# A change to a kernel

A Trainium2 kernel in raw Bass. Each change is traced through the code before it is run; then its result is given, and at the end why.

## The inputs

The reference program's inputs, by name, type and shape:

~~~text
x: float32 [16, 256, 256]
ctx_1024: float32 [16, 256, 256]
L0_xattn_igate_kernel: float32 [768, 8]
L0_xattn_igate_bias: float32 [8]
L0_xattn_fgate_kernel: float32 [768, 8]
L0_xattn_fgate_bias: float32 [8]
L0_xattn_outnorm_weight: float32 [8, 32]
L0_ffn_w12: float32 [8, 1024, 256]
L0_ffn_w3: float32 [8, 256, 512]
L0_ffn_gate_w: float32 [8, 256]
~~~

## The kernel

This version passes the check below. Parts that the changes do not touch are left out, as marked.

~~~python
from contextlib import ExitStack
import numpy as np
import concourse.bass as bass
from concourse import mybir
ALU = mybir.AluOpType
ACT = mybir.ActivationFunctionType
AX = mybir.AxisListType
F32 = mybir.dt.float32
F32R = mybir.dt.float32r
BF16 = mybir.dt.bfloat16
F16 = mybir.dt.float16
I32 = mybir.dt.int32
U32 = mybir.dt.uint32
P = 128
B, S, E = 16, 256, 256
NH, DH = 8, 32
NE, HID = 8, 512
TOPK = 2
NC = S // P
NK = E // P
HG = P // DH
NG = NH // HG
DV = DH + 1
# ... lines 24 to 26 left out
TILES = (N * TOPK + NE * (P - 1)) // P
# ... lines 28 to 34 left out
LN_EPS, HEAD_EPS, NORM_EPS = 1e-5, 1e-6, 1e-6
PARTS = 3
MASKED = -1e30
LARGEST = 1e12
# ... lines 39 to 44 stand in the diff
    eng.wait_ge(sem, value)
class Steps:
    def __init__(self, eng, sem, base):
        self.eng, self.sem, self.base, self.n = eng, sem, base, 0
    def then(self, ins):
        ins.then_inc(self.sem, 1)
# ... lines 51 to 58 stand in the diff
    x_t = x.rearrange("(b c p) e -> b p c e", c=NC, p=P)
    ctx_t = ctx.rearrange("(b c p) e -> b p c e", c=NC, p=P)
    ctxv_t = ctxv.rearrange("(b c p) e -> b p c e", c=NC, p=P)
    ctxT_t = ctxT.rearrange("(k p) (b s) -> b p k s", p=P, s=S)
    out_t = out[0:N, :].rearrange("(b c p) e -> b p c e", c=NC, p=P)
    table_t = table[0:N, 0:E].rearrange("(b c p) e -> b p c e", c=NC, p=P)
    with ExitStack() as stack:
        def sb(name, shape, dt=F32, on=None):
            return (on or stack).enter_context(nc.sbuf_tensor(name, shape, dt))
        def sem(name):
            return stack.enter_context(nc.semaphore(name))
        weighs = stack.enter_context(nc.psum_tensor("weighs", [P, 2, 512], F32))
        dots = stack.enter_context(nc.psum_tensor("dots", [P, 2, 512], F32))
        bank = [weighs[:, 0, :], weighs[:, 1, :], dots[:, 0, :], dots[:, 1, :]]
        bank += [stack.enter_context(nc.psum_tensor(f"bank{i}", [P, 512], F32)) for i in range(4, 8)]
        w12h = sb("w12h", [P, NE, NK, 2 * HID], F32R)
        w12l = sb("w12l", [P, NE, NK, 2 * HID], F32R)
        id_f = sb("id_f", [P, P])
# ... lines 77 to 83 left out
        early = ExitStack()
        cols = sb("cols", [P, 4, B * NH], on=early)
# ... lines 86 to 121 stand in the diff
        D, C = (sb(n, [P, 2, HG * P], on=m) for n in ("d", "c"))
        X = [sb(f"x3_{i}", [P, NC, NH, DH], on=m) for i in range(2)]
        TOT = [sb(f"tot{i}", [P, NC * NH, DV], on=m) for i in range(2)]
# ... lines 125 to 130 left out
        lnv3 = sb("lnv3", [P, NC], on=m)
# ... lines 132 to 137 stand in the diff
        r = ExitStack()
        SCN = NT * NE
# ... lines 140 to 154 left out
        fil, count, turns = rt("fil", TILES), rt("count", TILES), rt("turns", TILES)
# ... lines 156 to 170 left out
        def sems(*names):
            return tuple(sem(n) for n in names)
        def two(name):
# ... lines 174 to 192 stand in the diff
        vw_ready, kv_psum, kvb_ready, pv_group, inter_ready = sems(
            "vw_ready", "kv_psum", "kvb_ready", "pv_group", "inter_ready")
        o0_taken, o1_taken, post_steps, cen_ready, sq_ready = sems(
# ... lines 196 to 206 left out
        xg_in = [sem(f"xg_in_{i}") for i in range(NX)]
        xt_psum, xh_ready, xl_ready, up_ready, sg_ready, hd_ready = sems(
            "xt_psum", "xh_ready", "xl_ready", "up_ready", "sg_ready", "hd_ready")
# ... lines 210 to 223 stand in the diff
            with eng.Fori(2, B // 2 - 1) as it:
                step(it * 2, 0)
                step(it * 2 + 1, 1)
            for b in range(B - 2, B + 3):
                step(b, b % 2)
        def has(b, back):
            return not isinstance(b, int) or 0 <= b - back < B
        def expert_tiles(eng, step):
# ... lines 232 to 236 left out
            for x in range(NX):
                step(TILES // NX * NX + x, x)
        def stages(j):
# ... lines 240 to 279 stand in the diff
                sp.dma_start(gate_w[:], gateT.rearrange("p (k g) -> p k g", k=NK)).then_inc(late_consts, 16)
                sp.dma_start(tri[:], trib.rearrange("p (a q) -> p a q", a=2)).then_inc(late_consts, 16)
                sp.dma_start(onwb[:], onw.rearrange("p (h d) -> p h d", h=NH)).then_inc(late_consts, 16)
                sp.wait_ge(zero_rows, 1)
# ... lines 284 to 362 stand in the diff
                sp.wait_ge(row_out[i], 16 * (B // 2))
            sp.wait_ge(score_ready, B)
            sp.dma_start(floor16[:], floors).then_inc(slot_consts, 16)
# ... lines 366 to 372 stand in the diff
            sp.wait_ge(probs_ready, 1)
            sp.dma_start(table[0:N, E:ROW].rearrange("(t p) e -> p t e", p=P),
                         pw[:].rearrange("p (t e) -> p t e", e=NE)).then_inc(probs_out, 16)
            sp.wait_ge(w3_in, 16 * NE)
            sp.wait_ge(probs_out, 16)
            def order(j, o):
                at = sp.value_load(clear[0:1, bass.ds(j, 1)], min_val=16, max_val=16 * TILES)
# ... lines 380 to 393 left out
        def _(act):
            def power(out_, log_, in_, column, counter, n, ready):
# ... lines 396 to 405 stand in the diff
                    act.wait_ge(ln1_steps, K1 * (b + 1))
                    power(rs1[x][:], lnv1[x][:], mv1[x][:, :, 1], 0, ln1_log, b + 1, ln1_rstd)
# ... lines 408 to 452 stand in the diff
                    act.wait_ge(e_ready, k + 1)
                    wait(act, c_ready, k - 1)
                    nc.scalar.activation(D[:, r_, :], weighs[:, r_, :], ACT.Exp).then_inc(d_ready, 1)
            def step(b, i):
# ... lines 457 to 492 left out
                if has(b, 2):
                    act.wait_ge(nb_ready, b - 1)
                    for c in range(NC):
# ... lines 496 to 509 stand in the diff
                i, o = x % 2, 1 - x % 2
# ... lines 511 to 538 left out
            nc.scalar.copy(XH[0][:].rearrange("p k s -> p (k s)"), bank[4][:, 0:E]).then_inc(xh_ready, 1)
            weigh(0, 0)
            expert_tiles(act, expert)
# ... lines 542 to 551 stand in the diff
                for c in range(NC):
                    v.bn_stats(st_[:, c, :], rows_[:, c]).then_inc(counter, 1)
                dve.wait_ge(counter, K1 * b + NC)
# ... lines 555 to 557 left out
            def stage1(b, x):
                if has(b, 0):
                    dve.wait_ge(x1_in[x], 4 * (b - x) + 16)
                    statistics(ln1_steps, b, X1[x], st1[x], mv1[x])
                if has(b, 1):
                    a_, y, o = b - 1, (x - 1) % 4, 1 - x % 2
                    dve.wait_ge(ln1_rstd, a_ + 1)
                    wait(dve, qT_psum, a_ - 1)
                    for c in range(NC):
# ... lines 567 to 595 stand in the diff
                return t[:].rearrange("p (t e) -> p t e", e=NE)
            def top2(lo, hi):
# ... lines 598 to 615 left out
            def step(b, i):
                pb, lb, o = b - 1, b - 2, 1 - i
                post, late = has(b, 1), has(b, 2)
                st = Steps(dve, post_steps, K3 * pb)
# ... lines 620 to 625 stand in the diff
# ... lines 626 to 640 left out
                if post:
# ... lines 642 to 647 left out
                    v.tensor_tensor(tot_[:, NH:, :], tot_[:, NH:, :],
                                    bank[5][:, 0:NH * DV].rearrange("p (h d) -> p h d", h=NH),
# ... lines 650 to 655 stand in the diff
                    sums = tot_[:, :, DH]
                    v.scalar_tensor_tensor(wabs[:], sums, -1.0, sums, ALU.mult, ALU.max)
# ... lines 658 to 669 left out
                if post:
                    dve.wait_ge(sq_ready, b)
                    st.then(v.tensor_reduce(var[:], X2N[o][:].rearrange("p c (h d) -> p (c h) d", h=NH), AX.X, ALU.add))
                    v.scalar_tensor_tensor(z[:], var[:], 1.0 / DH, least[:], ALU.mult, ALU.add).then_inc(z_ready, 1)
                    assert st.n == K3, st.n
# ... lines 675 to 680 stand in the diff
                    top2(0, EARLY)
                if has(b, 3):
# ... lines 683 to 763 left out
            def low(j, i):
                dve.wait_ge(xh_ready, j + 1)
                wait(dve, up_ready, 2 * (j - 1))
                v.tensor_tensor(XL[i][:].rearrange("p k s -> p (k s)"), bank[4][:, 0:E],
                                XH[i][:].bitcast(F32).rearrange("p k s -> p (k s)"),
                                ALU.subtract).then_inc(xl_ready, 1)
# ... lines 770 to 797 left out
            dve.wait_ge(w3_in, 16 * NE)
            dve.wait_ge(tables, 1)
            expert_tiles(dve, expert)
# ... lines 801 to 837 stand in the diff
# ... lines 838 to 841 left out
            def step(b, i):
                pb, o = b - 2, 1 - i
                if has(b, 2) and not (isinstance(b, int) and b == B + 1):
                    parts_ = [TOT[i][:, c * NH:(c + 1) * NH, 0:DH] for c in range(NC)]
                    pool.wait_ge(sc_ready, pb + 1)
                    for c in range(NC):
                        ins = q.tensor_tensor(parts_[c], parts_[c], sc[:, c * NH:(c + 1) * NH].unsqueeze(2)
                                              .broadcast_to([P, NH, DH]), ALU.mult).then_inc(mix_steps, 1)
                    for c in range(NC):
                        pool.wait_ge(mix_steps, 2 * NC * pb + c + 1)
                        if c == NC - 1:
                            pool.sem_inc(y_done, 1)
                        q.tensor_tensor(parts_[c], parts_[c], onwb[:], ALU.mult).then_inc(mix_steps, 1)
                    pool.wait_ge(inx[i], 8 * (pb - i) + 16)
                    for c in range(NC):
                        pool.wait_ge(mix_steps, 2 * NC * pb + NC + c + 1)
# ... lines 858 to 870 stand in the diff
# ... lines 871 to 874 left out
            def add(j):
# ... lines 876 to 896 left out
        def _(pe):
# ... lines 898 to 908 left out
            def gates(b, x):
                pe.wait_ge(qT_ready, b + 1)
                pe.wait_ge(ct1_in[x], 4 * (b - x) + 16)
                wait(pe, gates_ready, b - 1)
# ... lines 913 to 934 stand in the diff
                if c == 0:
                    pe.wait_ge(in3[i], loaded(b, i, LOADS3))
                for r_ in range(2):
                    k = (b * NC + c) * 2 + r_
                    wait(pe, d_ready, k - 1)
                    for a_ in range(2):
                        at = c * P + a_ * HALF
# ... lines 942 to 947 left out
            def scores_(b, i, c):
                wait(pe, c_ready, (b * NC + c) * 2)
# ... lines 950 to 956 stand in the diff
            def values(b, i, c):
# ... lines 958 to 963 left out
                for h in range(NH):
                    hg, j = h // HG, h % HG
# ... lines 966 to 971 left out
            def step(b, i):
# ... lines 973 to 982 left out
                if late:
# ... lines 984 to 986 left out
                    for n in range(NC * NK):
# ... lines 988 to 1002 stand in the diff
# ... lines 1003 to 1005 left out
                    for c in range(NC):
                        at = NH * DV + c * NE
# ... lines 1008 to 1011 left out
                if has(b + 1, 0):
                    exponents(b + 1, o, 0)
# ... lines 1014 to 1020 stand in the diff
# ... lines 1021 to 1033 left out
            def expert(j, x):
# ... lines 1035 to 1060 left out
                if down:
# ... lines 1062 to 1069 left out
                    for k in range(KH):
# ... lines 1071 to 1076 stand in the diff
def kernel(x, ctx_1024, L0_xattn_igate_kernel, L0_xattn_igate_bias, L0_xattn_fgate_kernel,
# ... lines 1078 to 1084 left out
        fb=L0_xattn_fgate_bias, onw=L0_xattn_outnorm_weight, w12=L0_ffn_w12, w3=L0_ffn_w3,
# ... lines 1086 to 1097 left out
    ins = {
        "x": a["x"].reshape(N, E),
        "ctx": ctx2,
        "ctxv": np.concatenate([ctx2.reshape(N, NH, DH), np.ones((N, NH, 1), np.float32)], axis=2).reshape(N, NH * DV),
        "ctxT": ctx2.T,
        "gkq": gk[0], "gkk": gk[1], "gkv": gk[2],
# ... lines 1104 to 1129 left out
~~~

## The check

Each version is built for the chip and then run in the instruction-level simulator with its race detector on. The run must end, and the outputs must be finite and agree with the reference within bounds. A version can fail by a data race, a semaphore race, a deadlock, NaN or inf, wrong values, a read of memory that it has not written, or a refusal by the build. The simulator fills memory that was never written with NaN and refuses most reads of bytes that still belong to an earlier tile. The race detector takes semaphore waits and drains, with what follows from them, as order. Queue order serves between TensorE's matmuls and transposes, except in the row-tile case below; on another engine it does not order a compute instruction's write after an earlier compute instruction's read, whatever the distance. It also counts as data races, when nothing orders them, two engines on one PSUM bank and 32-partition quadrant, reads included; two matmuls from different row tiles of one tiling mode into one bank and quadrant; and two Pool instructions in which different Q7 cores both read or both write the same 16 partitions, the cores being counted from each operand's start partition. A wait on an engine's compute instruction covers its earlier compute instructions. Most reads of SBUF or PSUM bytes last written under another tensor's name are refused, padding included.

## Change 1, to the kernel above

~~~diff
--- before.py
+++ after.py
@@ -39,6 +39,11 @@
 HALF = P // 2
 GROWS = PARTS * (NH + 1)
 MROWS = GROWS + HALF + 1
+LEAD = 4
+AHEAD = slice(P - LEAD * NH, P)
+REST = slice(0, P - LEAD * NH)
+PIECES = NE * NK * 2
+KEPT = PIECES - B
 def wait(eng, sem, value):
     if isinstance(value, int) and value <= 0:
         return
@@ -51,8 +56,6 @@
         self.n += 1
         self.eng.wait_ge(self.sem, self.base + self.n)
 def build(nc, x, ctx, ctxv, ctxT, gkq, gkk, gkv, ibias, fbias, onw, w12T, w3T, gateT, ident, lgc, rmc, trib, iota, iota16, codes, floors, spares, out):
-    qT_dram = nc.dram_tensor("qT_scratch", (B, P, NG, S), F32).ap()
-    gate_dram = nc.dram_tensor("gate_scratch", (B, 2 * NH, S), F32).ap()
     negM_dram = nc.dram_tensor("negM_scratch", (PARTS, B * NH, S), BF16).ap()
     g_dram = nc.dram_tensor("g_scratch", (B, PARTS, NH, S), BF16).ap()
     table = nc.dram_tensor("token_table", (ROWS, ROW), F32).ap()
@@ -86,36 +89,35 @@
         eps = sb("eps", [P, 2], on=early)
         onwb = sb("onwb", [P, NH, DH], on=early)
         wst = [sb(f"wst{i}", [P, HID], on=early) for i in range(2)]
-        KT = [sb(f"kt{i}", [P, NG, S], on=early) for i in range(2)]
         KVB = [sb(f"kvb{i}", [P, NG, HG, DV], on=early) for i in range(2)]
         RM = [sb(f"rm{i}", [MROWS, NH, S], BF16, on=early) for i in range(2)]
         LG = [sb(f"lg{i}", [MROWS, 2, S], BF16, on=early) for i in range(2)]
         QBD = [sb(f"qbd{i}", [P, NG, HG, S], on=early) for i in range(2)]
+        flat_h = w12h[:].rearrange("p e k h -> p (e k h)")
+        flat_l = w12l[:].rearrange("p e k h -> p (e k h)")
+        def room(flat_, at, width):
+            return flat_[:, at * HID:at * HID + width].bitcast(F32)
+        def kept(flat_, b):
+            return flat_[:, bass.ds((b + KEPT) * HID, HID)].bitcast(F32).rearrange("p (k s) -> p k s", k=NK)
         a = ExitStack()
         gq, gk, gv, gc = (sb(n, [P, NK, 2 * NH], on=a) for n in ("gq", "gk", "gv", "gc"))
         ib, fb = (sb(n, [P, 1], on=a) for n in ("ib", "fb"))
-        Q1 = [sb(f"q1_{i}", [P, NC, E], on=a) for i in range(2)]
-        QT1 = [sb(f"qt1_{i}", [P, NK, S], on=a) for i in range(2)]
         GS1 = [sb(f"gs1_{i}", [2 * NH, S], on=a) for i in range(2)]
         st1 = [sb(f"st1_{i}", [P, NC, 6], on=a) for i in range(4)]
         mv1 = [sb(f"mv1_{i}", [P, NC, 2], on=a) for i in range(4)]
         lnv1 = [sb(f"lnv1_{i}", [P, NC], on=a) for i in range(4)]
         rs1 = [sb(f"rs1_{i}", [P, NC], on=a) for i in range(4)]
         parts = sb("parts", [P, 2, PARTS, S], BF16, on=a)
-        rest = sb("rest", [P, 2, PARTS - 1, S], on=a)
-        zeros = sb("zeros", [P, S], on=a)
         zrow = sb("zrow", [P, ROW], on=a)
-        a1 = ExitStack()
-        X1 = [sb(f"x1_{i}", [P, NC, E], on=a1) for i in range(4)]
-        CT1 = [sb(f"ct1_{i}", [P, NK, S], on=a1) for i in range(4)]
-        a1.close()
+        FREE = KEPT // 2
+        X1 = [room(flat_h, FREE + i, HID).rearrange("p (c e) -> p c e", c=NC) for i in range(4)]
+        Q1 = [room(flat_h, FREE + 4 + i, HID).rearrange("p (c e) -> p c e", c=NC) for i in range(2)]
+        dcol = room(flat_h, FREE + 6, HID).rearrange("p (a s) -> p a s", a=4)
+        zeros = room(flat_h, FREE + 7, S)
         gi, gf, fa, fm, fe, fl, lsg, cs, g, M, negM, mx = (
-            sb(n, [P, S], on=a) for n in ("gi", "gf", "fa", "fm", "fe", "fl", "lsg", "cs", "g_", "M_",
-                                          "negM", "mx"))
-        dcol = sb("dcol", [P, 4, P], on=a)
-        a.close()
+            room(flat_l, FREE, KEPT // 2 * HID)[:, n * S:(n + 1) * S] for n in range(12))
+        rest = room(flat_l, FREE + 6, 2 * HID).rearrange("p (a q s) -> p a q s", a=2, q=PARTS - 1)
         m = ExitStack()
-        QTB = [sb(f"qtb{i}", [P, NG, P], on=m) for i in range(2)]
         KN = [sb(f"kn{i}", [P, E], on=m) for i in range(2)]
         AUG = [sb(f"aug{i}", [P, NC, NH, DV], on=m) for i in range(2)]
         VW = [sb(f"vw{i}", [P, NH, DV], on=m) for i in range(2)]
@@ -132,6 +134,7 @@
         rs3 = sb("rs3", [P, NC], on=m)
         nb3 = sb("nb3", [P, NC], on=m)
         m.close()
+        a.close()
         early.close()
         f = ExitStack()
         w3 = sb("w3", [P, NE, KH, E], on=f)
@@ -174,19 +177,19 @@
             return [sem(f"{name}_{i}") for i in range(2)]
         consts_in, zero_rows, zero_out = sems("consts_in", "zero_rows", "zero_out")
         dve_carrier, pool_carrier = sems("dve_carrier", "pool_carrier")
-        qT_out, gate_out = two("qT_out"), two("gate_out")
+        gate_out = two("gate_out")
         x1_in, ct1_in = ([sem(f"{n}_{i}") for i in range(4)] for n in ("x1_in", "ct1_in"))
         ln1_steps, ln1_log, ln1_rstd, q_ready, eps_set = sems(
             "ln1_steps", "ln1_log", "ln1_rstd", "q_ready", "eps_set")
         qT_psum, qT_ready, gates_psum, gates_ready, gc_ready = sems(
             "qT_psum", "qT_ready", "gates_psum", "gates_ready", "gc_ready")
-        pair_in, pair_dve, pair_act, m_parts, g_parts, g_there, g_rest, parts_out = sems(
-            "pair_in", "pair_dve", "pair_act", "m_parts", "g_parts", "g_there", "g_rest", "parts_out")
-        abs_ready, log_ready, g_ready, dcol_ready, cols_psum, cols_ready = sems(
-            "abs_ready", "log_ready", "g_ready", "dcol_ready", "cols_psum", "cols_ready")
+        pair_dve, pair_act, m_parts, g_parts, g_there, g_rest, parts_out = sems(
+            "pair_dve", "pair_act", "m_parts", "g_parts", "g_there", "g_rest", "parts_out")
+        abs_ready, log_ready, g_ready, dcol_ready, cols_psum, cols_ready, fm_ready = sems(
+            "abs_ready", "log_ready", "g_ready", "dcol_ready", "cols_psum", "cols_ready", "fm_ready")
         wst_in = two("wst_in")
-        pieces2_in = [sem(f"pieces2_in_{n}") for n in range(B // 2 - 2)]
-        w_hi, w_lo = sems("w_hi", "w_lo")
+        late_in = sems(*(f"late_in_{n}" for n in range(KEPT // 2)))
+        w_hi, w_lo, dcol_zero = sems("w_hi", "w_lo", "dcol_zero")
         in3, inv3, inx, x_out, row_out = two("in3"), two("inv3"), two("inx"), two("x_out"), two("row_out")
         zeroed, late_consts, y_done, tail_steps = sems("zeroed", "late_consts", "y_done", "tail_steps")
         e_ready, d_ready, s_ready, c_ready = sems("e_ready", "d_ready", "s_ready", "c_ready")
@@ -210,14 +213,6 @@
         ht_psum, hth_ready, htl_ready, y_psum, ys_ready, pc_ready = sems(
             "ht_psum", "hth_ready", "htl_ready", "y_psum", "ys_ready", "pc_ready")
         w3h_ready, w3l_ready = sems("w3h_ready", "w3l_ready")
-        def gating(eng, step, peeled=4):
-            for b in range(peeled):
-                step(b, b % 4)
-            with eng.Fori(peeled // 4, B // 4) as it:
-                for x in range(4):
-                    step(it * 4 + x, x)
-            for b in range(B, B + 2):
-                step(b, b % 4)
         def mixing(eng, step):
             for b in range(4):
                 step(b, b % 2)
@@ -240,40 +235,32 @@
             if not isinstance(j, int):
                 return True, True, True
             return j < TILES, j + 1 < TILES, j >= 1
-        def flat(t):
-            return t[:].rearrange("p k s -> p (k s)")
         N_CONST, N_LATE, N_ROWS = 4, 6, 12
-        PIECES0, PIECES2 = (0, 2), tuple(range(4, B, 2))
-        W0 = len(PIECES0)
-        EARLY2 = 2
-        W1 = W0 + B
-        W2 = W1 + len(PIECES2)
-        BUF2 = [flat(t) for t in (Q1[0], Q1[1], QT1[0], QT1[1])] + [t[:] for t in wst]
-        IN0, IN1 = 16 * W0 // 2, 16 * (W0 + B // 2) // 2
+        W1 = KEPT // 2
+        W2 = W1 + B
+        IN1 = 16 * W1 // 2
         K1 = 2 * NC
-        LOADS3 = 1 + HG + 3
-        LOADSV = 3
-        def load2(eng, n):
-            at = PIECES2[n] * HID
-            eng.dma_start(BUF2[n], w12T[:, at:at + HID]).then_inc(pieces2_in[n], 16)
+        LOADS3 = 3 + HG
+        LOADSV = 2
         def loaded(b, i, n):
             return 16 * n * ((b - i) // 2 + 1) if isinstance(b, int) else (b - i) * (8 * n) + 16 * n
-        def three_parts(eng, ops, src, k, counter):
+        def three_parts(eng, ops, src, rows_, counter, base_):
             for q in range(PARTS):
-                ops.tensor_copy(parts[:, k, q, :], src[:]).then_inc(counter, 1)
+                ops.tensor_copy(parts[rows_, 0, q, :], src[rows_, :]).then_inc(counter, 1)
                 if q + 1 < PARTS:
-                    eng.wait_ge(counter, 2 * q + 1)
-                    ops.tensor_tensor(rest[:, k, q, :], src[:], parts[:, k, q, :], ALU.subtract).then_inc(counter, 1)
-                    eng.wait_ge(counter, 2 * q + 2)
-                    src = rest[:, k, q, :]
+                    eng.wait_ge(counter, base_ + 2 * q + 1)
+                    ops.tensor_tensor(rest[rows_, 0, q, :], src[rows_, :], parts[rows_, 0, q, :],
+                                      ALU.subtract).then_inc(counter, 1)
+                    eng.wait_ge(counter, base_ + 2 * q + 2)
+                    src = rest[:, 0, q, :]
         block = stack.enter_context(nc.Block())
         @block.sync
         def _(sp):
-            for b in range(2):
-                sp.dma_start(X1[b][:], x_t[b]).then_inc(x1_in[b], 16)
+            sp.dma_start(X1[0], x_t[0]).then_inc(x1_in[0], 16)
             sp.dma_start(id_f[:], ident).then_inc(consts_in, 16)
             for dst, src in ((gq, gkq), (gk, gkk), (gv, gkv)):
                 sp.dma_start(dst[:], src.rearrange("p (k g) -> p k g", k=NK)).then_inc(consts_in, 16)
+            sp.dma_start(X1[1], x_t[1]).then_inc(x1_in[1], 16)
             def later_constants():
                 for dst, src in ((ib, ibias), (fb, fbias), (io, iota)):
                     sp.dma_start(dst[:], src).then_inc(late_consts, 16)
@@ -284,79 +271,77 @@
                 for at in (N, N + P):
                     sp.dma_start(table[at:at + P, :], zrow[:]).then_inc(zero_out, 16)
                     sp.dma_start(out[at:at + P, :], zrow[:, 0:E]).then_inc(zero_out, 16)
-            def stage1(b, x):
-                old, o = b - 5, 1 - x % 2
-                if has(b, 0) and (not isinstance(b, int) or b >= 2):
-                    wait(sp, q_ready, b - 3)
-                    sp.dma_start(X1[x][:], x_t[b]).then_inc(x1_in[x], 16)
-                if has(b, 5):
-                    sp.wait_ge(qT_ready, old + 1)
-                    sp.dma_start(qT_dram[old], QT1[o][:]).then_inc(qT_out[o], 16)
-                if has(b, 1):
-                    y = (x + 3) % 4
-                    wait(sp, gates_psum, b - 4)
-                    sp.dma_start(CT1[y][:], ctxT_t[b - 1]).then_inc(ct1_in[y], 16)
-                if isinstance(b, int) and b == 3:
-                    later_constants()
-                if has(b, 5):
-                    sp.wait_ge(gates_ready, old + 1)
-                    sp.dma_start(gate_dram[old], GS1[o][:]).then_inc(gate_out[o], 16)
-            gating(sp, stage1, peeled=8)
-            for b in range(B + 2, B + 5):
-                stage1(b, b % 4)
-            for i in range(2):
-                sp.wait_ge(gate_out[i], 16 * (B // 2))
-            for k, dst in enumerate((gi, gf)):
-                sp.dma_start(dst[:], gate_dram[:, k * NH:(k + 1) * NH, :]).then_inc(pair_in, 16)
-            for i in range(2):
+            def mask_constants(i):
                 for lo, hi in ((0, PARTS), (GROWS, MROWS - 1), (MROWS - 1, MROWS)):
                     sp.dma_start(LG[i][lo:hi, :, :], lgc[lo:hi, :].rearrange("q (a s) -> q a s", a=2)
                                  ).then_inc(mask_rows, 16)
                 for lo, hi in ((PARTS, GROWS), (GROWS, MROWS - 1), (MROWS - 1, MROWS)):
                     sp.dma_start(RM[i][lo:hi, :, :], rmc[lo:hi, :].rearrange("q (h s) -> q h s", h=NH)
                                  ).then_inc(mask_rows, 16)
-            def load_scores(b, i):
-                sp.dma_start(KT[i][:], ctxT_t[b]).then_inc(in3[i], 16)
+            def pair_rows(part):
+                rows_ = (AHEAD, REST)[part]
+                lo, hi = ((0, LEAD), (LEAD, B))[part]
+                for q in range(PARTS):
+                    sp.wait_ge(g_parts, PARTS * part + q + 1)
+                    sp.dma_start(g_dram[lo:hi, q], parts[rows_, 1, q, :]).then_inc(parts_out, 16)
+                sp.wait_ge(m_parts, (2 * PARTS - 1) * (part + 1))
+                sp.dma_start(negM_dram[:, lo * NH:hi * NH, :].rearrange("q a s -> a q s"), parts[rows_, 0]
+                             ).then_inc(parts_out, 16)
+            def load_queries(b, i):
                 for j in range(HG):
-                    sp.dma_start(QBD[i][j * DH:(j + 1) * DH, :, j, :],
-                                 qT_dram[b, j * DH:(j + 1) * DH]).then_inc(in3[i], 16)
-            for i in range(2):
-                sp.wait_ge(qT_out[i], 16 * (B // 2))
-            sp.wait_ge(zeroed, 1)
-            load_scores(0, 0)
-            sp.wait_ge(gates_psum, B)
-            sp.wait_ge(w_lo, W1)
-            for n in range(EARLY2, len(PIECES2)):
-                load2(sp, n)
-            for q in range(PARTS):
-                sp.wait_ge(g_parts, q + 1)
-                sp.dma_start(g_dram[:, q], parts[:, 1, q, :]).then_inc(parts_out, 16)
-            sp.wait_ge(m_parts, 2 * PARTS - 1)
-            sp.dma_start(negM_dram.rearrange("a q s -> q a s"), parts[:, 0]).then_inc(parts_out, 16)
-            sp.wait_ge(parts_out, 16 * (1 + PARTS))
-            sp.wait_ge(zero_out, 64)
-            sp.wait_ge(cols_ready, 1)
+                    rows_ = slice(j * DH, (j + 1) * DH)
+                    sp.dma_start(QBD[i][rows_, :, j, :], kept(flat_h, b)[rows_]).then_inc(in3[i], 16)
+            def load_gates(b, i):
+                for a_ in range(2):
+                    sp.dma_start(LG[i][PARTS:GROWS, a_, :], g_dram[b].rearrange("q h s -> (q h) s")
+                                 ).then_inc(in3[i], 16)
+                sp.dma_start(RM[i][0:PARTS, :, :],
+                             negM_dram[:, bass.ds(b * NH, NH), :]).then_inc(in3[i], 16)
+            for b in range(B + 5):
+                old = b - 5
+                if 2 <= b < B:
+                    wait(sp, q_ready, b - 3)
+                    sp.dma_start(X1[b % 4], x_t[b]).then_inc(x1_in[b % 4], 16)
+                if 1 <= b <= B:
+                    wait(sp, gates_psum, b - 4)
+                    sp.dma_start(kept(flat_l, b - 1), ctxT_t[b - 1]).then_inc(ct1_in[(b - 1) % 4], 16)
+                if b == 3:
+                    later_constants()
+                if b in (9, 11):
+                    mask_constants((b - 9) // 2)
+                if 0 <= old:
+                    sp.wait_ge(gates_ready, old + 1)
+                    at = (old - LEAD) % B * NH
+                    for k, dst in enumerate((gi, gf)):
+                        sp.dma_start(dst[at:at + NH, :], GS1[old % 2][k * NH:(k + 1) * NH, :]
+                                     ).then_inc(gate_out[old % 2], 16)
+                if b == B:
+                    pair_rows(0)
+                    sp.wait_ge(zeroed, 1)
+                    load_queries(0, 0)
+                if b == B + 1:
+                    sp.wait_ge(parts_out, 16 * (1 + PARTS))
+                    load_gates(0, 0)
             def step(b, i):
                 o = 1 - i
                 if has(b, 0):
                     wait(sp, s_ready, 2 * NG * (b - 1))
-                    for a_ in range(2):
-                        sp.dma_start(LG[i][PARTS:GROWS, a_, :], g_dram[b].rearrange("q h s -> (q h) s")
-                                     ).then_inc(in3[i], 16)
-                    sp.dma_start(RM[i][0:PARTS, :, :],
-                                 negM_dram[:, bass.ds(b * NH, NH), :]).then_inc(in3[i], 16)
+                    if isinstance(b, int) and b == LEAD:
+                        sp.wait_ge(parts_out, 32 * (1 + PARTS))
                     if not isinstance(b, int) or b >= 1:
-                        load_scores(b, i)
+                        load_gates(b, i)
+                        load_queries(b, i)
                 if has(b, 2):
                     wait(sp, x_out[i], 8 * (b - 2 - i))
                     sp.dma_start(X[i][:].rearrange("p c h d -> p c (h d)"), x_t[b - 2]).then_inc(inx[i], 16)
                 if has(b, 0):
                     wait(sp, pv_group, NC * (b - 1))
-                    if isinstance(b, int) and b == 0:
-                        sp.wait_ge(w_lo, W2 - len(wst))
                     sp.dma_start(AUG[i][:].rearrange("p c h d -> p c (h d)"), ctxv_t[b]).then_inc(inv3[i], 16)
                     sp.dma_start(KN[i][:], ctx_t[b, :, 0, :]).then_inc(inv3[i], 16)
-                    sp.dma_start(QTB[i][:], qT_dram[b, :, :, P:S]).then_inc(inv3[i], 16)
+                if isinstance(b, int) and b == LEAD - 1:
+                    pair_rows(1)
+                if isinstance(b, int) and b == LEAD:
+                    sp.wait_ge(zero_out, 64)
             mixing(sp, step)
             for i in range(2):
                 sp.wait_ge(x_out[i], 16 * (B // 2))
@@ -366,7 +351,10 @@
             sp.dma_start(spare[:], spares).then_inc(slot_consts, 16)
             sp.dma_start(io16[:], iota16).then_inc(codes_in, 16)
             sp.dma_start(code[:], codes).then_inc(codes_in, 16)
-            sp.wait_ge(w_lo, W2 + B)
+            for n in range(KEPT // 2):
+                at = (KEPT // 2 + n) * HID
+                sp.dma_start(room(flat_l, KEPT // 2 + n, HID), w12T[:, at:at + HID]).then_inc(late_in[n], 16)
+            sp.wait_ge(w_lo, W2)
             for e in range(NE):
                 sp.dma_start(w3[:, e], w3T[:, e * KH * E:(e + 1) * KH * E].rearrange(
                     "p (k d) -> p k d", k=KH)).then_inc(w3_in, 16)
@@ -396,10 +384,9 @@
                 nc.scalar.activation(log_, in_, ACT.Ln, bias=eps[:, column:column + 1]).then_inc(counter, 1)
                 act.wait_ge(counter, n)
                 nc.scalar.activation(out_, log_, ACT.Exp, scale=-0.5).then_inc(ready, 1)
-            def high(piece, src, count, arrived, steps=1):
+            def high(piece, src, count, arrived):
                 act.wait_ge(arrived, count)
-                nc.scalar.copy(w12h[:].rearrange("p e k h -> p (e k h)")[:, bass.ds(piece * HID, HID)],
-                               src).then_inc(w_hi, steps)
+                nc.scalar.copy(flat_h[:, bass.ds(piece * HID, HID)], src).then_inc(w_hi, 1)
             def stage1(b, x):
                 i, o = x % 2, 1 - x % 2
                 if has(b, 0):
@@ -408,45 +395,50 @@
                 if has(b, 1):
                     a_ = b - 1
                     act.wait_ge(qT_psum, a_ + 1)
-                    wait(act, gates_psum, a_ - 1)
-                    wait(act, qT_out[o], 8 * (a_ - o))
-                    nc.scalar.copy(QT1[o][:].rearrange("p k s -> p (k s)"), bank[o][:]).then_inc(qT_ready, 1)
+                    nc.scalar.copy(kept(flat_h, a_).rearrange("p k s -> p (k s)"), bank[o][:]).then_inc(qT_ready, 1)
                 if has(b, 2):
                     a_ = b - 2
                     act.wait_ge(gates_psum, a_ + 1)
-                    wait(act, gate_out[i], 8 * (a_ - i))
+                    wait(act, gate_out[i], 16 * (a_ - i))
                     nc.scalar.copy(GS1[i][:], bank[2 + i][0:2 * NH, 0:S]).then_inc(gates_ready, 1)
-                if x % 2 and has(b, 2):
-                    old = (x - 2) % 4
-                    high(b - 2, wst[old // 2][:], IN0 + 4 * (b - 2 - old) + 16, wst_in[old // 2], steps=2)
+                if b % 2 and has(b, 2):
+                    n = (b - 3) // 2
+                    high(n, wst[n % 2][:], 16 * (n // 2 + 1), wst_in[n % 2])
+            def forget(part):
+                rows_ = (AHEAD, REST)[part]
+                for i in range(2):
+                    act.wait_ge(gate_out[i], 16 * (LEAD, B)[part])
+                nc.scalar.activation(fa[rows_, :], gf[rows_, :], ACT.Abs, bias=fb[rows_, 0:1]).then_inc(abs_ready, 1)
+                act.wait_ge(abs_ready, part + 1)
+                nc.scalar.activation(fe[rows_, :], fa[rows_, :], ACT.Exp, scale=-1.0).then_inc(pair_act, 1)
+                act.wait_ge(pair_act, part + 1)
+                nc.scalar.activation(fl[rows_, :], fe[rows_, :], ACT.Ln, bias=1.0).then_inc(log_ready, 1)
+            def gate_parts(part, lo, hi):
+                rows_ = (AHEAD, REST)[part]
+                for q in range(lo, hi):
+                    act.wait_ge(g_rest, PARTS * part + q + 1)
+                    src = g[rows_, :] if q == 0 else rest[rows_, 1, q - 1, :]
+                    nc.scalar.copy(parts[rows_, 1, q, :], src).then_inc(g_parts, 1)
+            def decays(part):
+                rows_ = (AHEAD, REST)[part]
+                act.wait_ge(g_ready, part + 1)
+                act.wait_ge(dcol_zero, 1)
+                nc.scalar.activation(dcol[rows_, 0, :], g[rows_, 0:P], ACT.Exp, bias=negM[rows_, P - 1:P])
+                nc.scalar.activation(dcol[rows_, 1, :], negM[rows_, P:S], ACT.Exp, bias=M[rows_, P - 1:P])
+                nc.scalar.activation(dcol[rows_, 2:4, :].rearrange("p a s -> p (a s)"), mx[rows_, :], ACT.Exp,
+                                     scale=-1.0).then_inc(dcol_ready, 1)
             nc.scalar.preload_act_table_set("natural_log_exp_and_others")
-            for n, piece in enumerate(PIECES0):
-                high(piece, wst[n][:], 16, wst_in[n])
             act.wait_ge(eps_set, 1)
-            gating(act, stage1)
-            def pieces2(lo, hi):
-                for n in range(lo, hi):
-                    high(PIECES2[n], BUF2[n], 16, pieces2_in[n])
-            act.wait_ge(qT_psum, B)
-            for n in range(EARLY2):
-                load2(act, n)
-            pieces2(0, EARLY2)
-            act.wait_ge(pair_in, 32)
-            nc.scalar.activation(fa[:], gf[:], ACT.Abs, bias=fb[:, 0:1]).then_inc(abs_ready, 1)
-            act.wait_ge(abs_ready, 1)
-            nc.scalar.activation(fe[:], fa[:], ACT.Exp, scale=-1.0).then_inc(pair_act, 1)
-            act.wait_ge(pair_act, 1)
-            nc.scalar.activation(fl[:], fe[:], ACT.Ln, bias=1.0).then_inc(log_ready, 1)
-            for q in range(PARTS):
-                act.wait_ge(g_rest, q + 1)
-                src = g[:] if q == 0 else rest[:, 1, q - 1, :]
-                nc.scalar.copy(parts[:, 1, q, :], src).then_inc(g_parts, 1)
-            act.wait_ge(g_ready, 1)
-            nc.scalar.activation(dcol[:, 0, :], g[:, 0:P], ACT.Exp, bias=negM[:, P - 1:P])
-            nc.scalar.activation(dcol[:, 1, :], negM[:, P:S], ACT.Exp, bias=M[:, P - 1:P])
-            nc.scalar.activation(dcol[:, 2:4, :].rearrange("p a s -> p (a s)"), mx[:], ACT.Exp,
-                                 scale=-1.0).then_inc(dcol_ready, 1)
-            pieces2(EARLY2, len(PIECES2))
+            for b in range(B + 2):
+                stage1(b, b % 4)
+                if b == 8:
+                    act.wait_ge(late_consts, 16 * N_LATE)
+                    forget(0)
+                if b == 11:
+                    gate_parts(0, 0, 2)
+                    decays(0)
+                if b == 12:
+                    gate_parts(0, 2, 3)
             def weights(b, c):
                 for r_ in range(2):
                     k = (b * NC + c) * 2 + r_
@@ -496,14 +488,23 @@
                         ins = nc.scalar.activation(X2N[i][:, c, :], X[i][:, c].rearrange("p h d -> p (h d)"),
                                                    ACT.Identity, bias=nb3[:, c:c + 1], scale=rs3[:, c:c + 1])
                     ins.then_inc(x2n_ready, 1)
+                if isinstance(b, int) and b == 0:
+                    forget(1)
+                if isinstance(b, int) and b == 1:
+                    gate_parts(1, 0, 2)
+                    decays(1)
+                    gate_parts(1, 2, 3)
                 if has(b, 0):
-                    high(b + B, wst[i][:], IN1 + 8 * (b - i) + 16, wst_in[i])
+                    act.wait_ge(inter_ready, b + 1)
+                    high(b + KEPT, wst[i][:], IN1 + 8 * (b - i) + 16, wst_in[i])
                 if has(b, 2):
                     act.wait_ge(x2n_ready, b - 1)
                     act.dma_start(out_t[b - 2], X[i][:].rearrange("p c h d -> p c (h d)")).then_inc(x_out[i], 16)
                     act.dma_start(table_t[b - 2], X2N[i][:]).then_inc(row_out[i], 16)
             weights(0, 0)
             mixing(act, step)
+            for n in range(KEPT // 2):
+                high(KEPT // 2 + n, room(flat_l, KEPT // 2 + n, HID), 16, late_in[n])
             act.wait_ge(r_diff, 1)
             nc.scalar.activation(ex[:], first[:], ACT.Exp).then_inc(r_exp, 1)
             def expert(j, x):
@@ -542,10 +543,11 @@
         @block.vector
         def _(dve):
             v = nc.vector
-            v.memset(zeros[:], 0.0).then_inc(pair_dve, 1)
+            v.memset(zeros, 0.0).then_inc(pair_dve, 1)
             v.memset(eps[:, 0:1], LN_EPS)
             v.memset(eps[:, 1:2], HEAD_EPS).then_inc(eps_set, 1)
             v.memset(zrow[:], 0.0).then_inc(zero_rows, 1)
+            v.memset(dcol, 0.0).then_inc(dcol_zero, 1)
             dve.wait_ge(consts_in, 16 * N_CONST)
             v.tensor_tensor(gc[:], gk[:], gv[:], ALU.add).then_inc(gc_ready, 1)
             def statistics(counter, b, rows_, st_, mv_):
@@ -567,29 +569,49 @@
                         ins = v.tensor_scalar(Q1[o][:, c, :], X1[y][:, c, :], mv1[y][:, c, 0:1],
                                               rs1[y][:, c:c + 1], ALU.subtract, ALU.mult)
                     ins.then_inc(q_ready, 1)
-            gating(dve, stage1)
-            for i in range(2):
-                v.memset(QBD[i][:], 0.0)
-                ins = v.memset(KVB[i][:], 0.0)
-            ins.then_inc(zeroed, 1)
-            dve.wait_ge(late_consts, 16 * N_LATE)
-            st = Steps(dve, pair_dve, 1)
-            dve.wait_ge(pair_in, 32)
-            dve.wait_ge(pair_dve, 1)
-            st.then(v.tensor_scalar(fm[:], gf[:], fb[:, 0:1], 0.0, ALU.add, ALU.min))
-            dve.wait_ge(log_ready, 1)
-            st.then(v.tensor_tensor(lsg[:], fm[:], fl[:], ALU.subtract))
-            st.then(v.tensor_tensor_scan(cs[:], lsg[:], zeros[:], 0.0, ALU.add, ALU.add))
-            st.then(v.scalar_tensor_tensor(g[:], gi[:], ib[:, 0:1], cs[:], ALU.add, ALU.subtract))
-            dve.sem_inc(g_there, 1)
-            st.then(v.tensor_tensor_scan(M[:], g[:], g[:], -3.0e38, ALU.max, ALU.max))
-            st.then(v.tensor_scalar(negM[:], M[:], -1.0, None, ALU.mult))
-            v.tensor_tensor(mx[:], cs[:], M[:], ALU.add).then_inc(g_ready, 1)
-            three_parts(dve, v, negM, 0, m_parts)
-            dve.wait_ge(cols_psum, 1)
-            v.tensor_copy(cols[:, 0:2].rearrange("p a q -> p (a q)"), bank[0][:, 0:2 * P])
-            v.tensor_scalar(cols[:, 2:4].rearrange("p a q -> p (a q)"), bank[0][:, 2 * P:], NORM_EPS, LARGEST,
-                            ALU.add, ALU.min).then_inc(cols_ready, 1)
+            K2 = 5
+            def preactivation(part):
+                rows_ = (AHEAD, REST)[part]
+                st = Steps(dve, pair_dve, 1 + K2 * part)
+                for i in range(2):
+                    dve.wait_ge(gate_out[i], 16 * (LEAD, B)[part])
+                dve.wait_ge(late_consts, 16 * N_LATE)
+                dve.wait_ge(pair_dve, 1)
+                v.tensor_scalar(fm[rows_, :], gf[rows_, :], fb[rows_, 0:1], 0.0, ALU.add, ALU.min
+                                ).then_inc(fm_ready, 1)
+                dve.wait_ge(fm_ready, part + 1)
+                dve.wait_ge(log_ready, part + 1)
+                st.then(v.tensor_tensor(lsg[rows_, :], fm[rows_, :], fl[rows_, :], ALU.subtract))
+                st.then(v.tensor_tensor_scan(cs[rows_, :], lsg[rows_, :], zeros[rows_, :], 0.0, ALU.add, ALU.add))
+                st.then(v.scalar_tensor_tensor(g[rows_, :], gi[rows_, :], ib[rows_, 0:1], cs[rows_, :],
+                                               ALU.add, ALU.subtract))
+                dve.sem_inc(g_there, 1)
+            def maxima(part):
+                rows_ = (AHEAD, REST)[part]
+                st = Steps(dve, pair_dve, 1 + K2 * part)
+                st.n = 3
+                st.then(v.tensor_tensor_scan(M[rows_, :], g[rows_, :], g[rows_, :], -3.0e38, ALU.max, ALU.max))
+                st.then(v.tensor_scalar(negM[rows_, :], M[rows_, :], -1.0, None, ALU.mult))
+                v.tensor_tensor(mx[rows_, :], cs[rows_, :], M[rows_, :], ALU.add).then_inc(g_ready, 1)
+                assert st.n == K2, st.n
+            def columns(part, from_):
+                lo, hi = ((0, LEAD * NH), (LEAD * NH, B * NH))[part]
+                rows_ = (AHEAD, REST)[part]
+                dve.wait_ge(cols_psum, part + 1)
+                at = from_[:].rearrange("p (a q) -> p a q", a=4)[:, :, rows_]
+                v.tensor_copy(cols[:, 0:2, lo:hi], at[:, 0:2])
+                v.tensor_scalar(cols[:, 2:4, lo:hi], at[:, 2:4], NORM_EPS, LARGEST,
+                                ALU.add, ALU.min).then_inc(cols_ready, 1)
+            for b in range(B + 1):
+                stage1(b, b % 4)
+                if b == 8:
+                    preactivation(0)
+                if b == 10:
+                    maxima(0)
+                if b == 11:
+                    three_parts(dve, v, negM, AHEAD, m_parts, 0)
+                if b == 14:
+                    columns(0, bank[4])
             routing = Steps(dve, r_steps, 0)
             EARLY = NC * (B - 1)
             def te(t):
@@ -620,6 +642,9 @@
                 tot_ = TOT[o]
                 vals = tot_[:, :, 0:DH]
                 def combine(c):
+                    if c == 1 and isinstance(b, int) and b == 1:
+                        preactivation(1)
+                        maxima(1)
                     for r_ in range(2):
                         k = (b * NC + c) * 2 + r_
                         dve.wait_ge(s_ready, k + 1)
@@ -650,6 +675,8 @@
                                     ALU.add).then_inc(o1_taken, 1)
                 if has(b, 0):
                     combine(0)
+                if isinstance(b, int) and b == 2:
+                    columns(1, bank[7])
                 if post:
                     dve.wait_ge(o1_taken, b)
                     dve.wait_ge(o0_taken, b)
@@ -675,6 +702,8 @@
                 if late:
                     dve.wait_ge(rstd3, lb + 1)
                     v.scalar_tensor_tensor(nb3[:], mv3[:, :, 0], -1.0, rs3[:], ALU.mult, ALU.mult).then_inc(nb_ready, 1)
+                if isinstance(b, int) and b == 1:
+                    three_parts(dve, v, negM, REST, m_parts, 2 * PARTS - 1)
                 if isinstance(b, int) and b == B + 2:
                     dve.wait_ge(score_ready, B - 1)
                     dve.wait_ge(inter_ready, B)
@@ -801,37 +830,37 @@
         @block.gpsimd
         def _(pool):
             q = nc.gpsimd
-            def low(piece, src, count, steps=1):
+            def low(piece, src, count):
                 pool.wait_ge(w_hi, count)
                 at = bass.ds(piece * HID, HID)
-                q.tensor_tensor(w12l[:].rearrange("p e k h -> p (e k h)")[:, at], src,
-                                w12h[:].bitcast(F32).rearrange("p e k h -> p (e k h)")[:, at],
-                                ALU.subtract).then_inc(w_lo, steps)
+                q.tensor_tensor(flat_l[:, at], src, flat_h[:, at].bitcast(F32), ALU.subtract).then_inc(w_lo, 1)
             def load_w(piece, i, count):
                 wait(pool, w_lo, count)
                 pool.sem_inc(pool_carrier, 1)
                 q.dma_start(wst[i][:], w12T[:, bass.ds(piece * HID, HID)]).then_inc(wst_in[i], 16)
-            def stage1(b, x):
-                if x % 2:
-                    if has(b, 0):
-                        load_w(b, x // 2, max(b - 1, 1) if isinstance(b, int) else b - 1)
-                    if has(b, 2):
-                        low(b - 2, wst[(x - 2) % 4 // 2][:], W0 + b - 1, steps=2)
-            for n, piece in enumerate(PIECES0):
-                load_w(piece, n, 0)
-            for n, piece in enumerate(PIECES0):
-                low(piece, wst[n][:], n + 1)
-            gating(pool, stage1)
-            for n in range(EARLY2):
-                low(PIECES2[n], BUF2[n], W1 + n + 1)
-            pool.wait_ge(g_there, 1)
-            pool.sem_inc(g_rest, 1)
-            for k in range(PARTS - 1):
-                pool.wait_ge(g_parts, k + 1)
-                src = g[:] if k == 0 else rest[:, 1, k - 1, :]
-                q.tensor_tensor(rest[:, 1, k, :], src, parts[:, 1, k, :], ALU.subtract).then_inc(g_rest, 1)
-            for n in range(EARLY2, len(PIECES2)):
-                low(PIECES2[n], BUF2[n], W1 + n + 1)
+            def gate_rests(part):
+                rows_ = (AHEAD, REST)[part]
+                pool.wait_ge(g_there, part + 1)
+                pool.sem_inc(g_rest, 1)
+                for k in range(PARTS - 1):
+                    pool.wait_ge(g_parts, PARTS * part + k + 1)
+                    src = g[rows_, :] if k == 0 else rest[rows_, 1, k - 1, :]
+                    q.tensor_tensor(rest[rows_, 1, k, :], src, parts[rows_, 1, k, :], ALU.subtract).then_inc(g_rest, 1)
+            for i in range(2):
+                q.memset(QBD[i][:], 0.0)
+                ins = q.memset(KVB[i][:], 0.0)
+            ins.then_inc(zeroed, 1)
+            for b in range(B + 2):
+                if b % 2:
+                    n = (b - 1) // 2
+                    if n < W1:
+                        load_w(n, n % 2, n - 1)
+                    if n >= 1:
+                        low(n - 1, wst[(n - 1) % 2][:], n)
+                if b == 12:
+                    pool.wait_ge(w_lo, 5)
+                    gate_rests(0)
+                    pool.wait_ge(g_rest, PARTS)
             pool.wait_ge(cols_ready, 1)
             def weighted(b, i):
                 pool.wait_ge(inv3[i], loaded(b, i, LOADSV))
@@ -858,13 +887,19 @@
                         ins = q.tensor_tensor(X[i][:, c], X[i][:, c], parts_[c], ALU.add)
                     ins.then_inc(x2_ready, 1)
                 if has(b, 0):
-                    load_w(b + B, i, W2 - 1 + b)
+                    load_w(b + KEPT, i, W1 - 1 + b)
                 if has(b, 1):
-                    low(b - 1 + B, wst[o][:], W2 + b)
+                    low(b - 1 + KEPT, wst[o][:], W1 + b)
+                if isinstance(b, int) and b == 1:
+                    gate_rests(1)
+                if isinstance(b, int) and b == LEAD - 1:
+                    pool.wait_ge(cols_ready, 2)
                 if has(b + 1, 0):
                     weighted(b + 1, o)
             weighted(0, 0)
             mixing(pool, step)
+            for n in range(KEPT // 2):
+                low(KEPT // 2 + n, room(flat_l, KEPT // 2 + n, HID), W2 + n + 1)
             def gather(j):
                 x = j % NX
                 wait(pool, xt_psum, j - NX + 1)
@@ -913,22 +948,25 @@
                 i = x % 2
                 o = bank[2 + i][0:2 * NH, 0:S]
                 for k in range(NK):
-                    mm(o, gq[:, k, :], QT1[i][:, k, :], start=(k == 0), stop=False)
+                    mm(o, gq[:, k, :], kept(flat_h, b)[:, k, :], start=(k == 0), stop=False)
                 for k in range(NK):
-                    ins = mm(o, gc[:, k, :], CT1[x][:, k, :], start=False, stop=(k == NK - 1))
+                    ins = mm(o, gc[:, k, :], kept(flat_l, b)[:, k, :], start=False, stop=(k == NK - 1))
                 ins.then_inc(gates_psum, 1)
             def stage1(b, x):
                 if has(b, 1):
                     turn(b - 1, 1 - x % 2)
                 if has(b, 2):
                     gates(b - 2, (x - 2) % 4)
-            gating(pe, stage1)
-            pe.wait_ge(dcol_ready, 1)
-            for k in range(4):
-                ins = nc.tensor.transpose(bank[0][:, k * P:(k + 1) * P], dcol[:, k, :], id_f[:])
-            ins.then_inc(cols_psum, 1)
+            def columns(part, to):
+                pe.wait_ge(dcol_ready, part + 1)
+                for k in range(4):
+                    ins = nc.tensor.transpose(to[:, k * P:(k + 1) * P], dcol[:, k, :], id_f[:])
+                ins.then_inc(cols_psum, 1)
+            for b in range(B + 2):
+                stage1(b, b % 4)
+                if b == 13:
+                    columns(0, bank[4])
             pe.wait_ge(cols_ready, 1)
-            pe.wait_ge(w_lo, W2 - len(wst))
             pe.wait_ge(late_consts, 16 * N_LATE)
             pe.wait_ge(mask_rows, 16 * N_ROWS)
             def exponents(b, i, c):
@@ -950,7 +988,7 @@
                 for hg in range(NG):
                     for r_ in range(2):
                         rows_ = slice(r_ * 2 * DH, (r_ + 1) * 2 * DH)
-                        ins = mm(dots[:, r_, hg * 2 * P:(hg + 1) * 2 * P], KT[i][rows_, hg, c * P:(c + 1) * P],
+                        ins = mm(dots[:, r_, hg * 2 * P:(hg + 1) * 2 * P], kept(flat_l, b)[rows_, hg, c * P:(c + 1) * P],
                                  QBD[i][rows_, hg, r_ * 2:(r_ + 1) * 2, c * P:(c + 1) * P], start=True, stop=True)
                         if hg == NG - 1:
                             ins.then_inc(s_ready, 1)
@@ -988,15 +1026,20 @@
                         ins = nc.tensor.transpose(bank[7][:, n * P:(n + 1) * P],
                                                   X2N[o][:, n // NK, n % NK * P:(n % NK + 1) * P], id_f[:])
                     ins.then_inc(x2t_psum, 1)
+                if isinstance(b, int) and b == 2:
+                    pe.wait_ge(o1_taken, 2)
+                    columns(1, bank[7])
                 if main:
                     exponents(b, i, 1)
                     values(b, i, 0)
                     scores_(b, i, 1)
                     pe.wait_ge(kvb_ready, HG * (b + 1))
+                    if isinstance(b, int) and b == 2:
+                        pe.wait_ge(cols_ready, 2)
                     wait(pe, x2t_ready, b - 2)
                     wait(pe, o1_taken, b)
                     for n in range(NG):
-                        ins = mm(bank[7][:, n * HG * DV:(n + 1) * HG * DV], QTB[i][:, n, :],
+                        ins = mm(bank[7][:, n * HG * DV:(n + 1) * HG * DV], kept(flat_h, b)[:, n, P:S],
                                  KVB[i][:, n].rearrange("p j d -> p (j d)"), start=True, stop=True)
                     ins.then_inc(inter_ready, 1)
                 if late:
@@ -1014,7 +1057,8 @@
                 if main:
                     values(b, i, 1)
             exponents(0, 0, 0)
-            mixing(pe, step)
+            for b in range(B + 3):
+                step(b, b % 2)
             pe.wait_ge(r_ones, 1)
             mm(bank[0][:, 0:SCN], tri[:, 0, :], abf[:], start=True, stop=True)
             mm(bank[0][:, SCN:2 * SCN], tri[:, 1, :], abf[:], start=True, stop=True).then_inc(r_counts, 1)
@@ -1071,6 +1115,7 @@
                         ins = mm(acc, HTL[o][:, k, :], W3H[o][:, k * E:(k + 1) * E], start=False, stop=(k == KH - 1))
                     ins.then_inc(y_psum, 1)
             pe.wait_ge(tables, 1)
+            pe.wait_ge(w_lo, PIECES)
             rows(0, 0)
             expert_tiles(pe, expert)
 _OUT = (ROWS, E)
~~~

### Trace

1. Hunks in order.
- Constants: LEAD=4, AHEAD = partitions 96..127, REST = 0..95, PIECES=8*2*2=32, KEPT=16.
- `qT_dram`, `gate_dram` go; KT, QT1, QTB go.
- X1, Q1, dcol, zeros become views of w12h pieces 8..15; gi..mx and rest become views of w12l pieces 8..15; pieces 16..31 hold q^T (w12h) and ctxT (w12l).
- `a.close()` moves after `m.close()`.
- Semaphores: qT_out, pair_in, pieces2_in go; late_in, dcol_zero, fm_ready come. `gating` goes.
- SP: stage 1 unrolled, gates copied SBUF to SBUF, `pair_rows` in two parts, new waits in `step`.
- ACT, DVE, Pool: the gate chain is split into part 0 (batches 0..3, in stage 1) and part 1 (batches 4..15, in mixing).
- PE: `columns` twice, into bank 4 and bank 7; mixing unrolled; `pe.wait_ge(w_lo, PIECES)`.

2. Rooms. A piece is 512 fp32. X1 takes pieces 8..11, Q1 12..13, dcol 14, zeros half of 15. In w12l twelve S=256 rows take 6 pieces (8..13) and rest takes 14..15. `high` and `low` in stage 1 touch pieces 0..7 only, so nothing overlaps. Names stay w12h and w12l.

3. Space. `m` now sits above the rest of `a` (about 7 KiB: parts 3, GS1 2, zrow about 1, small ones), while KT (4 KiB) and QTB (2 KiB) leave. The top of `m` rises by about 1.2 KiB; the total cannot be formed, since allocation lines are left out.

4. Gate rows. `at = (old - LEAD) % B * NH`: old=0 gives 96, old=3 gives 120, old=4 gives 0, old=15 gives 88. AHEAD is batches 0..3. Each batch adds 32 to gate_out[old%2]; 16*LEAD=64 is two batches per parity, 16*B=256 is eight. Could old=4 lend counts to the wait for 64? ACT writes GS1[0] for batch 4 only after `wait(act, gate_out[i], 16 * (a_ - i))` = 64, and SP waits gates_ready 5 before that DMA. Closed.

5. Weight counts. Pool at b=3: `low(0, wst[0], 1)`; b=17: `low(7, wst[1], 8)`. ACT at b=17: n=7, wait 16*(3+1)=64 on wst_in[1]. In mixing `load_w(b+16, i, 7+b)`: b=0 waits 7, which is low(6), the last reader of wst[0]. `high` waits 64+16. W2=24, then 8 late pieces give 32=PIECES. Counts agree.

6. Overwriting q^T and ctxT. `high(b + KEPT)` comes after `act.wait_ge(inter_ready, b + 1)`; PE reads kept(flat_l, b) in both `scores_` and kept(flat_h, b) in the inter matmul before that increment, and QBD's DMA was awaited through in3. `low` on w12l follows w_hi. Closed.

7. Part 0 order. DVE b=8 needs log_ready 1 from ACT b=8, whose stage1(8) needs ln1_steps from DVE stage1(8), placed before `preactivation(0)`. ACT b=11 `gate_parts` needs g_rest from Pool b=12; Pool b=11 needs w_hi 5 from ACT stage1(11), placed before `gate_parts`. PE b=13 needs dcol_ready from ACT b=11. DVE b=14 needs cols_psum from PE b=13. No cycle. The transposes read all of dcol, and its REST rows are zeros by `v.memset(dcol, 0.0)`, ordered through dcol_zero.

8. Pool cores. Part 0 starts at partition 96, so core 0 serves 96..111, which core 6 serves in `low`. The GPSIMD page of the Trainium skill says consecutive Pool instructions are no barrier between cores. `pool.wait_ge(w_lo, 5)` waits for low(4), the last Pool compute before, and `pool.wait_ge(g_rest, PARTS)` follows. Closed.

9. pair_dve: zeros give 1, part 0 reaches 6, part 1 has base 6. m_parts: 5 then 10. g_parts: 3 then 6. parts_out: four DMAs per part, 64 then 128. in3: 2 LG + 1 RM + 4 QBD = 7 = LOADS3; inv3: AUG and KN = 2.

10. Part 1 through DRAM. At the end of SP step 3, `pair_rows(1)` issues DMAs into `g_dram[4:16, q]` and `negM_dram[:, 32:128, :]`, adding to parts_out. Who waits for them before `load_gates(4, 0)` reads `g_dram[4]`? The intended line is `if isinstance(b, int) and b == LEAD: sp.wait_ge(parts_out, 32 * (1 + PARTS))`. SP still runs `mixing(sp, step)`: `for b in range(4)` gives ints 0..3, then `eng.Fori(2, B // 2 - 1)` calls `step(it * 2, 0)`, so batch 4 is the first trip with `it`=2 and b is a register expression. `isinstance(b, int)` is then False when the body is emitted. The remaining ints are 14..18, none equal to 4. The wait is never emitted.

11. Does anything else order them? In the first Fori trip SP executes `wait(sp, s_ready, 2 * NG * (b - 1))`, which is 12 and concerns scores of batches 0..2, not the new DMAs. The waits in `pair_rows(1)` itself (g_parts 4..6, m_parts 10) come before its DMAs. The last parts_out wait is for 64, before `load_gates(0, 0)`. Both sets issue from SP, but the DMA page of the Trainium skill says a DMA that reads what an earlier one wrote is not ordered by the same queue; only the completion semaphore orders it. So the read of `g_dram[4]` and of negM_dram rows 32..39 is unordered with the writes. Had the data landed in time by luck, the pair would still lack an order.

12. The same guard hides `sp.wait_ge(zero_out, 64)` at `b == LEAD`: it is also never emitted, where the old code waited before mixing. Among the printed lines nothing else awaits the zero rows' DMAs of `table` and `out`, or their reads of zrow, which lies in `a`, closed before `f`. A second possible race, later.

13. Remaining places. PE's ints `b == 2` are met, as PE is unrolled and 2 < 4; DVE's `b == 2` and `b == 1`, ACT's 0 and 1, and Pool's `b == LEAD - 1` = 3 fall in `range(4)`. Only LEAD itself falls into the loop. Deadlock in part 1: ACT `forget(1)` in step 0 precedes DVE step 1, Pool `gate_rests(1)` follows `low` on w_hi 9 from ACT step 0. No cycle seen.

14. Ranking. The missing parts_out wait is certain on every schedule, since no instruction supplies the order, and it is met in the first trip of SP's loop. The zero_out loss comes after. Stale or unwritten bytes in DRAM would be the same pair seen by timing, but at least one step of mixing passes between write and read, so the detector's report of unordered accesses is the likelier form. The forecast is a data race on g_dram and negM_dram.

Verdict before the run: it fails with a data race (chance of passing: 5 in 100).

### Result

The version failed with a data race.

~~~text
PsumBankConflict: PSUM bank conflict (core 0): PE WRITE(dots) and the earlier Activation READ(dots) both use PSUM bank 2, partitions 0-31, and nothing orders them: the earlier instruction is Activation instruction #79 and engine PE is only synchronized with Activation instructions through #78.
Prior Instruction I-694 : ACT TensorCopy wait:S[gate_out_0]>=224 out=[dt.float32@gs1_0_set:[[256, 16], [1, 256]]] in=[dt.float32@dots_set:[[1024, 16], [1, 256]]]  update:S[gates_ready]++1
Current Instruction I-4415 :  PE Matmult out=[dt.float32@dots_set:[[1024, 128], [1, 256]]] in=[dt.float32@qbd0_set:[[2048, 64], [256, 2], [1, 128]], dt.float32@w12l_set+8192:[[16384, 64], [1, 128]]] start_tensor_calc=True stop_tensor_calc=True tile_size=(64, 128) tile_position=(0, 0) 
~~~

## Trying a fix

The ACT copy is `GS1[0]` reading `bank[2]`, half 0 of `dots`: its wait `gate_out_0` >= 224 is 16 * 14, so batch 14. The PE matmul reads `qbd0` and `w12l` offset 8192, hence `scores_(0, 0, 0)`, writing that bank. PE's last gate wait, in `gates(15, ...)`, is `gates_ready` 14, covering batch 13. The old `cols_ready` followed every gate; now `pe.wait_ge(cols_ready, 1)` follows only part 0, because the split at LEAD removed that order. A repair can give PE `gates_ready` 16 before mixing, which also covers batch 15 in bank 3. Trace steps 10 to 12 name another fault: SP's `b == LEAD` guards meet only loop registers, so their two waits are never emitted. These belong after `pair_rows(1)`, in the peeled step 3.

~~~diff
--- before.py
+++ after.py
@@ -327,6 +327,4 @@
                 if has(b, 0):
                     wait(sp, s_ready, 2 * NG * (b - 1))
-                    if isinstance(b, int) and b == LEAD:
-                        sp.wait_ge(parts_out, 32 * (1 + PARTS))
                     if not isinstance(b, int) or b >= 1:
                         load_gates(b, i)
@@ -341,5 +339,5 @@
                 if isinstance(b, int) and b == LEAD - 1:
                     pair_rows(1)
-                if isinstance(b, int) and b == LEAD:
+                    sp.wait_ge(parts_out, 32 * (1 + PARTS))
                     sp.wait_ge(zero_out, 64)
             mixing(sp, step)
@@ -968,4 +966,5 @@
                     columns(0, bank[4])
             pe.wait_ge(cols_ready, 1)
+            pe.wait_ge(gates_ready, B)
             pe.wait_ge(late_consts, 16 * N_LATE)
             pe.wait_ge(mask_rows, 16 * N_ROWS)
~~~

`gates_ready` reaches 16 in ACT's stage 1, before `weights(0, 0)`, and needs only gate matmuls that PE has already issued, so the new wait cannot deadlock. It orders both `dots` banks. The moved waits count 128 and 64, both complete without later SP work, and precede the first loop trip. No space is added. The remaining risk is another order that the old single gate chain supplied and that left-out lines rely on. Chance of passing: 66 in 100.

The patched version passed the check.

The run confirms that the patched version passes; it was not run on a chip. The patch cures the race and keeps the split. It orders a little more than the reported race needs: `exponents(0, 0, 0)`, which needs no bank of `dots`, waits too, and SP pauses after `pair_rows(1)`. No run tested the SP hunks alone. "needs only gate matmuls" is false: the copies also wait for SP's `gate_out` DMAs. "meet only loop registers" is false: the guards also meet ints, none equal to 4.

## Why change 1 failed

The rule that decides is in the message and on the Trainium skill's PSUM page: two engines on one bank and 32-partition quadrant must be ordered, reads included. Before the change, `pe.wait_ge(dcol_ready, 1)` gave that order, since ACT first waited for `pair_in` 32, whose loads came after every `gate_out`.

PE's other late sync with ACT, `qT_ready` 16 in `gates(15)`, ends at the q^T copy of batch 15, just before the gate copy of batch 14. By that page an overlap on a chip raises PSUM_COLLISION and can corrupt the read, and an early matmul would overwrite the gates. How often that happens was not run.

The trace in hindsight. The forecast of a data race was right, but it rested on a cause other than the reported one: the trace never compared PE's first use of banks 2 and 3 in mixing with ACT's last gate copies; step 7 checked part 0 only for cycles and for the zeros of dcol.

Steps 10 and 11 name a second fault, the parts_out wait that is never emitted because batch 4 falls in `eng.Fori(2, B // 2 - 1)`. The code bears this out; no result shows it, and the patched version does not have it.

Step 14 is false in "at least one step of mixing passes between write and read": SP issues `pair_rows(1)` at the end of step 3 and `load_gates(4, 0)` in step 4, so zero SP steps lie between. Its ranking also fails: the reported race comes in batch 0, not batch 4.

To carry over. When a chain is split so that its first part ends earlier, list every access that the old late wait ordered by the way, here PE's first writes to PSUM banks that ACT was still reading, and check each bank's last reader against the new waits.
